# A change to a kernel

A Trainium2 kernel in raw Bass. Each change is traced through the code before it is run; then its result is given, and at the end why.

## The inputs

From the reference program:

~~~python
kernel_name = 'mk_recurrent_d1_jaxref_r4_7b965c'
~~~

The reference program's inputs, by name, type and shape:

~~~text
L0_attn_x: float32 [4, 1024, 256]
L0_attn_time_mix_k: float32 [256]
L0_attn_time_mix_v: float32 [256]
L0_attn_time_mix_r: float32 [256]
L0_attn_time_decay: float32 [256]
L0_attn_time_first: float32 [256]
L0_attn_Wk: float32 [256, 256]
L0_attn_Wv: float32 [256, 256]
L0_attn_Wr: float32 [256, 256]
L0_attn_Wo: float32 [256, 256]
L0_attn_ln_w: float32 [256]
L0_attn_ln_b: float32 [256]
L0_ffn_router_weight: float32 [8, 256]
L0_ffn_correction_bias: float32 [8]
L0_ffn_w_gate: float32 [8, 256, 128]
L0_ffn_w_up: float32 [8, 256, 128]
L0_ffn_w_down: float32 [8, 128, 256]
L0_ffn_sw_gate: float32 [256, 128]
L0_ffn_sw_up: float32 [256, 128]
L0_ffn_sw_down: float32 [128, 256]
~~~

## The kernel

This version passes the check below. Parts that the changes do not touch are left out, as marked.

~~~python
from contextlib import ExitStack
import concourse.bass as bass
from concourse import mybir
F32 = mybir.dt.float32
F32R = mybir.dt.float32r
BF16 = mybir.dt.bfloat16
I32 = mybir.dt.int32
U32 = mybir.dt.uint32
ALU = mybir.AluOpType
ACT = mybir.ActivationFunctionType
AX = mybir.AxisListType
ds = bass.ds
P = 128
BATCH, SEQ, C = 4, 1024, 256
TOKENS = BATCH * SEQ
KC = C // P
EXPERTS, INNER, TOPK = 8, 128, 2
TILES = TOKENS // P
GROUP = 512
GT = GROUP // P
GROUPS = TOKENS // GROUP
ROW = C + 2
SORTED_TILES = TOKENS * TOPK // P + EXPERTS
SORTED_ROWS = SORTED_TILES * P
EW = 2 * KC * INNER + C
SHARED = EXPERTS
LN_EPS = 1e-5
OUT_OF_RANGE = float(TOKENS * TOPK)
REMOVED = -1e30
XRING, YRING = 8, 8
# ... lines 31 to 43 left out
def gated_time_mix_kernel(nc, x, vectors, bias, router, wk_wo, wr_wv, expert_w, out):
    sorted_rows = nc.dram_tensor("sorted_rows", [SORTED_ROWS, ROW], F32).ap()
    expert_rows = nc.dram_tensor("expert_rows", [TOKENS * TOPK, C], F32).ap()
    x_tiles = x.rearrange("b (j p) c -> p (b j) c", p=P)
    out_tiles = out.rearrange("b (j p) c -> p (b j) c", p=P)
    expert_tiles = expert_rows.rearrange("(j p k) c -> p j (k c)", p=P, k=TOPK)
    with ExitStack() as ctx:
        def sb(name, shape, dt=F32):
            return ctx.enter_context(nc.sbuf_tensor(name, shape, dt))
        def sem(name):
            return ctx.enter_context(nc.semaphore(name))
        rows = sb("rows", [P, TILES, ROW])
        shared_out = sb("shared_out", [P, TILES * C])
        wx_hi = sb("wx_hi", [P, EXPERTS + 1, EW], F32R)
        wx_lo = sb("wx_lo", [P, EXPERTS + 1, EW], F32R)
# ... lines 59 to 66 stand in the diff
        mid_lo = sb("mid_lo", [P, 2, GROUP], F32R)
        xring = sb("xring", [P, XRING, ROW])
        pad_row = sb("pad_row", [P, ROW])
        dest = sb("dest", [P, XRING], U32)
        vec = sb("vec", [P, 7, KC])
        mk, mv, mr, v_decay, v_first, ln_w, ln_b = range(7)
        bias_sb = sb("bias_sb", [P, EXPERTS])
        router_f = sb("router_f", [P, KC, EXPERTS])
        decay = sb("decay", [P, KC])
        first = sb("first", [P, KC])
        stats = sb("stats", [P, TILES, 6])
        mean = sb("mean", [P, TILES])
        var = sb("var", [P, TILES])
        rstd = sb("rstd", [P, TILES])
        rstd2 = sb("rstd2", [P, TILES])
        tmp_a = sb("tmp_a", [P, TILES])
        tmp_b = sb("tmp_b", [P, TILES])
        ident = sb("ident", [P, P])
        before = sb("before", [P, P], BF16)
# ... lines 86 to 88 left out
        weight1 = sb("weight1", [P, TILES])
        weight2 = sb("weight2", [P, TILES])
# ... lines 91 to 95 left out
        scratch = sb("scratch", [P, 8196])
# ... lines 97 to 99 left out
        stage = scratch[:, 0:9 * EW].rearrange("p (e w) -> p e w", e=9)
        silu_g = scratch[:, 9 * EW:9 * EW + GROUP]
        h_shared = scratch[:, 9 * EW + GROUP:9 * EW + 2 * GROUP]
        GK = KC * GROUP
        z = scratch[:, 0:GK].rearrange("p (t c) -> p t c", t=GT)
        xt = [scratch[:, GK + h * KC * (GROUP + 1):GK + (h + 1) * KC * (GROUP + 1)].rearrange(
            "p (k t) -> p k t", k=KC) for h in range(2)]
        at = GK + 2 * KC * (GROUP + 1)
        diff = [scratch[:, at:at + GK], sb("diff_odd", [P, GK])[:]]
        mix_k = scratch[:, at + GK:at + 2 * GK]
        rwkv = scratch[:, at + 2 * GK:at + 3 * GK]
        y_new = scratch[:, at + 3 * GK:at + 4 * GK]
        r_gate = scratch[:, at + 4 * GK:at + 5 * GK]
# ... lines 113 to 126 stand in the diff
        rows_kept = sem("rows_kept")
        vec_in, router_in, shared_in = sem("vec_in"), sem("router_in"), sem("shared_in")
        attn_in, experts_in, wa_in = sem("attn_in"), sem("experts_in"), sem("wa_in")
        pads_out = sem("pads_out")
# ... lines 131 to 138 stand in the diff
        shared_w_set, params_set = sem("shared_w_set"), sem("params_set")
        dve_step = sem("dve_step")
        var_eps, root_set, norm_set = sem("var_eps"), sem("root_set"), sem("norm_set")
        rstd2_set = sem("rstd2_set")
        xn_set, t_done, thi_set, tlo_set = sem("xn_set"), sem("t_done"), sem("thi_set"), sem("tlo_set")
# ... lines 144 to 149 stand in the diff
        mix_k_set, mix_r_set, mix_v_set = sem("mix_k_set"), sem("mix_r_set"), sem("mix_v_set")
        k_hi_set, k_lo_set, k_done = sem("k_hi_set"), sem("k_lo_set"), sem("k_done")
        r_done, r_set, v_done = sem("r_done"), sem("r_set"), sem("v_done")
        scan_set, k_read, v_read, rwkv_set = sem("scan_set"), sem("k_read"), sem("v_read"), sem("rwkv_set")
        rwhi_set, rwlo_set, y_done = sem("rwhi_set"), sem("rwlo_set"), sem("y_done")
        last_set = sem("last_set")
        y_copied, s_set = sem("y_copied"), sem("s_set")
        e_t_done, e_hi_set, e_lo_set, e_gu_done = sem("e_t_done"), sem("e_hi_set"), sem("e_lo_set"), sem("e_gu_done")
        e_silu_set, e_h_set, e_ht_done = sem("e_silu_set"), sem("e_h_set"), sem("e_ht_done")
        e_hhi_set, e_hlo_set, e_down_done = sem("e_hhi_set"), sem("e_hlo_set"), sem("e_down_done")
        e_y_set = [sem("e_y_even_set"), sem("e_y_odd_set")]
        dest_set, scatter_ready = sem("dest_set"), sem("scatter_ready")
        part_set, routed_set, sum_set, silu_y_set = sem("part_set"), sem("routed_set"), sem("sum_set"), sem("silu_y_set")
        gated_set, out_set = sem("gated_set"), sem("out_set")
        block = ctx.enter_context(nc.Block())
        def f32(ap):
            return ap.bitcast(F32)
        @block.sync
        def _(sp):
# ... lines 169 to 179 left out
            sp.dma_start(sorted_rows.rearrange("(i p) c -> p i c", p=P),
                         pad_row[:].unsqueeze(1).to_broadcast([P, SORTED_TILES, ROW])).then_inc(pads_out, 16)
            for g in range(GROUPS):
                sp.wait_ge(scattered[g], 16 * TOPK * GT)
            sp.wait_ge(r_done, 2 * GROUPS)
            sp.wait_ge(v_done, 2 * GROUPS)
            def load_sorted(i, slot, reused):
                if reused:
                    sp.wait_ge(e_t_done, i - XRING + 1)
                    sp.wait_ge(dest_set, i - XRING + 1)
# ... lines 190 to 220 stand in the diff
            nc.gpsimd.memset(pad_row[:, C:C + 1], OUT_OF_RANGE).then_inc(pad_set, 1)
            nc.gpsimd.memset(pad_row[:, C + 1:C + 2], -1.0).then_inc(pad_set, 1)
            nc.gpsimd.memset(ident[:], 0.0).then_inc(const_set, 1)
            nc.gpsimd.memset(ones[:], 1.0).then_inc(const_set, 1)
# ... lines 225 to 239 left out
            def difference(g):
                b = g % 2
                pool.wait_ge(xt_set, 2 * g + 2)
                if g >= 2:
                    pool.wait_ge(mix_v_set, 2 * g - 2)
                if b == 1:
                    nc.gpsimd.tensor_copy(xt[1][:, :, 0:1], xt[0][:, :, GROUP:GROUP + 1]).then_inc(edge_set, 1)
                    pool.wait_ge(edge_set, g // 2 + 1)
                nc.gpsimd.tensor_tensor(diff[b].rearrange("p (k t) -> p k t", k=KC), xt[b][:, :, 1:GROUP + 1],
                                        xt[b][:, :, 0:GROUP], ALU.subtract).then_inc(diff_set, 1)
            def add_y(g):
                pool.wait_ge(scattered[g], 16 * TOPK * GT)
                pool.wait_ge(y_copied, 2 * g + 2)
                row = rows[:, g * GT:(g + 1) * GT, 0:C]
                nc.gpsimd.tensor_tensor(row, y_new.rearrange("p (t c) -> p t c", t=GT), row,
                                        ALU.add).then_inc(s_set, 1)
            pool.wait_ge(edge_zero, 1)
            difference(0)
            difference(1)
            pool.wait_ge(pads_out, 16)
# ... lines 260 to 275 stand in the diff
                pool.sem_inc(scatter_ready, 1)
                nc.gpsimd.indirect_dma_start(
                    expert_rows, bass.IndirectOffsetOnAxis(ap=dest[:, r:r + 1], axis=0),
                    yring[:, r % YRING, :], None, bounds_check=last_row,
                    oob_is_err=False).then_inc(yring_out[r % YRING], 16)
            last_row = pool.to_reg(TOKENS * TOPK - 1)
# ... lines 282 to 296 stand in the diff
            def shared_group(g, b, first_, last_):
                if not last_:
                    if not first_:
                        act.wait_ge(logit_done, g)
                        act.wait_ge(up_done, g)
                    t_hi(g + 1, 1 - b)
                act.wait_ge(xn_set, g * GT + GT)
                nc.scalar.copy(rows[:, ds(g * GT, GT), 0:C], x_norm[:, b * GT:(b + 1) * GT, :]).then_inc(rows_kept, 1)
# ... lines 305 to 307 left out
                nc.scalar.activation(silu_g, bank[:, 2, :], ACT.Silu).then_inc(silu_set, 1)
                if first_:
                    act.wait_ge(experts_in, 32)
                nc.scalar.copy(wx_hi[:, ds(g, 1)], stage[:, ds(g, 1)]).then_inc(experts_hi_set, 1)
                act.wait_ge(h_set, g + 1)
                nc.scalar.copy(mid_hi[:, b, :], h_shared).then_inc(hhi_set, 1)
                if not first_:
                    shared_store(g - 1)
            def shared_store(g):
                act.wait_ge(down_done, g + 1)
# ... lines 318 to 323 stand in the diff
            with act.Fori(0, (GROUPS - 2) // 2) as k:
# ... lines 325 to 337 stand in the diff
            def set_xt(g, b):
                act.wait_ge(zt_done, g + 1)
                for k in range(KC):
                    nc.scalar.activation(xt[b][:, k, 1:GROUP + 1], bank[:, k, :], ACT.Identity,
                                         bias=vec[:, ln_b, k:k + 1], scale=vec[:, ln_w, k:k + 1]).then_inc(xt_set, 1)
            def k_hi(g):
                act.wait_ge(mix_k_set, 2 * g + 2)
                nc.scalar.copy(in_hi[:, 0, :], mix_k).then_inc(k_hi_set, 1)
# ... lines 346 to 359 left out
            def mix_group(g, b, before_=True, before2=True, after1=True, after2=True):
# ... lines 361 to 372 left out
                if after1:
                    act.wait_ge(k_done, g + 1)
                    k_hi(g + 1)
                if before_:
# ... lines 377 to 382 stand in the diff
            set_z(1)
            act.wait_ge(logit_done, GROUPS)
            k_hi(0)
# ... lines 386 to 395 left out
            def step(s, u, half, peeled=False):
# ... lines 397 to 403 left out
                if has(1):
# ... lines 405 to 407 left out
                    nc.scalar.activation(silu_t[:, (u - 1) % 2, :], bank[:, 2 + (u - 1) % 2, 0:INNER],
                                         ACT.Silu).then_inc(e_silu_set, 1)
                if has(2):
                    act.wait_ge(e_ht_done, s - 1)
                    if has(4):
                        act.wait_ge(e_down_done, s - 3)
                    nc.scalar.copy(mid_hi[:, u % 2, 0:INNER], bank[:, 4 + u % 2, 0:INNER]).then_inc(e_hhi_set, 1)
                if has(3) and (u - 3) % 2 == 0:
                    act.wait_ge(e_down_done, s - 2)
                    if has(3 + YRING):
                        act.wait_ge(yring_out[(u - 3) % YRING], 2 * (s - 3 - (u - 3) % YRING))
# ... lines 419 to 434 stand in the diff
            scores, choice, best = et(1), et(2), et(3)
            half = EXPERTS // 2
            dve.wait_ge(score_set, 1)
            dve.wait_ge(vec_in, 32)
            link(nc.vector.tensor_tensor(choice, scores, bias_sb[:].unsqueeze(2).to_broadcast([P, EXPERTS, TILES]), ALU.add))
# ... lines 440 to 462 left out
            small = route_tmp[7].rearrange("p (x t) -> p x t", x=8)
            is_one, tmp = (et(8), et(9)), et(10)
            for n in range(TOPK):
                top = small[:, 0]
                link(nc.vector.tensor_reduce(top, best.rearrange("p e t -> p t e"), AX.X, ALU.max))
                link(nc.vector.tensor_tensor(tmp, best, top.unsqueeze(1).to_broadcast([P, EXPERTS, TILES]), ALU.is_equal))
                link(nc.vector.tensor_tensor(tmp, tmp, prefer, ALU.mult))
                link(nc.vector.tensor_reduce(top, tmp.rearrange("p e t -> p t e"), AX.X, ALU.max))
                link(nc.vector.tensor_tensor(is_one[n], tmp, top.unsqueeze(1).to_broadcast([P, EXPERTS, TILES]), ALU.is_equal))
                if n == 0:
# ... lines 473 to 486 stand in the diff
            dve.wait_ge(counted, 1)
            within, total = bank[:, 7, 0:ET], bank[:, 7, ET:2 * ET]
            link(nc.vector.tensor_tensor_scan(route_tmp[13], route_tmp[12], total, 0.0, ALU.mult, ALU.add))
            cnt = small[:, 5, 0:EXPERTS]
            tiles = small[:, 6, 0:EXPERTS]
            ends = small[:, 6, EXPERTS:2 * EXPERTS]
# ... lines 493 to 504 left out
            link(nc.vector.tensor_tensor(place, place, starts.unsqueeze(2).to_broadcast([P, EXPERTS, TILES]), ALU.add))
            for n, to in enumerate((place1, place2)):
                link(nc.vector.tensor_tensor(tmp, is_one[n], place, ALU.mult))
                link(nc.vector.tensor_reduce(small[:, 1 + n], tmp.rearrange("p e t -> p t e"), AX.X, ALU.add))
# ... lines 509 to 517 stand in the diff
                link(nc.vector.tensor_scalar(weight_at[:, lo:lo + n], small[:, 7, 0:n], float(EXPERTS - 1), float(EW),
                                             ALU.min, ALU.mult))
            dve.sem_inc(places_set, 1)
        @block.vector
        def _(dve):
            steps = [0]
            def link(ins):
                steps[0] += 1
# ... lines 526 to 538 stand in the diff
            link(nc.vector.tensor_tensor(tmp_a[:], stats[:, :, 1], stats[:, :, 4], ALU.subtract))
            link(nc.vector.tensor_tensor(tmp_a[:], tmp_a[:], tmp_a[:], ALU.mult))
            link(nc.vector.tensor_scalar(tmp_a[:], tmp_a[:], 0.25, None, ALU.mult))
            link(nc.vector.tensor_tensor(tmp_b[:], stats[:, :, 2], stats[:, :, 5], ALU.add))
            link(nc.vector.scalar_tensor_tensor(var[:], tmp_b[:], 1.0 / C, tmp_a[:], ALU.mult, ALU.add))
            def inverse_root(to, n):
                dve.wait_ge(root_set, n)
                link(nc.vector.reciprocal(to[:], tmp_b[:]))
                link(nc.vector.tensor_tensor(tmp_b[:], to[:], to[:], ALU.mult))
                link(nc.vector.tensor_tensor(tmp_b[:], tmp_b[:], tmp_a[:], ALU.mult))
                link(nc.vector.tensor_scalar(tmp_b[:], tmp_b[:], -0.5, 1.5, ALU.mult, ALU.add))
# ... lines 550 to 558 stand in the diff
                    dve.wait_ge(rows_kept, g - 1)
                for t in tiles:
                    nc.vector.tensor_scalar(x_norm[:, b * GT + t, :], rows[:, g * GT + t, 0:C],
                                            mean[:, ds(g * GT + t, 1)], rstd[:, ds(g * GT + t, 1)],
                                            ALU.subtract, ALU.mult).then_inc(xn_set, 1)
            def t_lo(g, b):
                dve.wait_ge(thi_set, g + 1)
                nc.vector.tensor_tensor(in_lo[:, b, :], bank[:, 0:2, :].rearrange("p a c -> p (a c)"),
                                        f32(in_hi[:, b, :]), ALU.subtract).then_inc(tlo_set, 1)
            def shared_group(g, b, first_, last_, xn_ahead=True):
# ... lines 569 to 579 left out
                nc.vector.tensor_tensor(h_shared, bank[:, 3, :], silu_g, ALU.mult).then_inc(h_set, 1)
                if xn_ahead:
                    set_xn(g + 2, b, range(GT // 2, GT))
                dve.wait_ge(hhi_set, g + 1)
                if not first_:
                    dve.wait_ge(down_done, g)
# ... lines 586 to 604 stand in the diff
                shared_group(2 * k + 2, 0, False, False)
# ... lines 606 to 615 stand in the diff
                    nc.vector.scalar_tensor_tensor(to[:, cols], diff[b][:, cols], vec[:, which, k:k + 1],
                                                   xt[b][:, k, 0:GROUP], ALU.mult, ALU.add).then_inc(done, 1)
            def k_lo(g):
# ... lines 619 to 624 stand in the diff
                    dve.wait_ge(v_done, 2 * g + k + 1)
                    cols = slice(k * GROUP, (k + 1) * GROUP)
                    nc.vector.tensor_tensor(rwkv[:, cols], rwkv[:, cols], bank[:, 4 + k, :],
                                            ALU.mult).then_inc(v_read, 1)
                for k in range(KC):
# ... lines 630 to 632 left out
                    nc.vector.tensor_tensor(rwkv[:, cols], rwkv[:, cols], r_gate[:, cols],
                                            ALU.mult).then_inc(rwkv_set, 1)
# ... lines 635 to 638 left out
            def scan(g, b, before_):
# ... lines 640 to 650 left out
                for k in range(KC):
                    cols = slice(k * GROUP, (k + 1) * GROUP)
                    nc.vector.scalar_tensor_tensor(rwkv[:, cols], rwkv[:, cols], first[:, k:k + 1],
                                                   bank[:, 2 + k, :], ALU.mult, ALU.add).then_inc(k_read, 1)
            def mix_group(g, b, before_=True, after1=True):
# ... lines 656 to 658 left out
                mixture(mix_v, mix_v_set, mv, g, b)
                if after1:
                    dve.wait_ge(diff_set, g + 2)
                    mixture(mix_k, mix_k_set, mk, g + 1, 1 - b)
# ... lines 663 to 672 stand in the diff
                mix_group(2 * k + 2, 0)
            mix_group(GROUPS - 1, 1, after1=False)
            finish_rwkv(GROUPS - 1)
            def step(s, u, half, peeled=False):
                def has(d):
                    return not peeled or 0 <= s - d < SORTED_TILES
                if has(0):
                    dve.wait_ge(e_hi_set, s + 1)
                    nc.vector.tensor_tensor(in_lo[:, u % 2, 0:C], bank[:, u % 2, 0:C], f32(in_hi[:, u % 2, 0:C]),
                                            ALU.subtract).then_inc(e_lo_set, 1)
# ... lines 683 to 688 left out
                if has(2):
                    dve.wait_ge(e_hhi_set, s - 1)
                    nc.vector.tensor_tensor(mid_lo[:, u % 2, 0:INNER], bank[:, 4 + u % 2, 0:INNER],
                                            f32(mid_hi[:, u % 2, 0:INNER]), ALU.subtract).then_inc(e_hlo_set, 1)
                if has(3):
# ... lines 694 to 697 left out
                    nc.vector.scalar_tensor_tensor(dest[:, slot:slot + 1], xring[:, slot, C + 1:C + 2],
                                                   my_place[:, ds(s - 3, 1)], xring[:, slot, C:C + 1],
                                                   ALU.is_equal, ALU.add).then_inc(dest_set, 1)
                if has(3) and (u - 3) % 2 == 1:
# ... lines 702 to 725 stand in the diff
            def product(out_ap, hi_l, lo_l, hi_r, lo_r, first_, last_, lolo=False):
                nc.tensor.matmul(out_ap, hi_l, hi_r, start=first_, stop=False)
                nc.tensor.matmul(out_ap, hi_l, lo_r, start=False, stop=False)
                if lolo:
                    nc.tensor.matmul(out_ap, lo_l, lo_r, start=False, stop=False)
                return nc.tensor.matmul(out_ap, lo_l, hi_r, start=False, stop=last_)
            def transposes(g, b):
                pe.wait_ge(xn_set, GT * (g + 1))
                for k in range(KC):
                    for t in range(GT):
                        mm = nc.tensor.transpose(bank[:, k, t * P:(t + 1) * P],
                                                 x_norm[:, b * GT + t, k * P:(k + 1) * P], ident[:])
                mm.then_inc(t_done, 1)
            def gate_up(g, b):
                pe.wait_ge(thi_set, g + 1)
                pe.wait_ge(tlo_set, g + 1)
                for n, done in ((0, gate_done), (1, up_done)):
                    for k in range(KC):
                        cols = slice((2 * k + n) * INNER, (2 * k + n + 1) * INNER)
                        tok = slice(k * GROUP, (k + 1) * GROUP)
                        mm = product(bank[:, 2 + n, :], wx_hi[:, SHARED, cols], wx_lo[:, SHARED, cols],
                                     in_hi[:, b, tok], in_lo[:, b, tok], k == 0, k == KC - 1)
                    mm.then_inc(done, 1)
            def down(g, b):
# ... lines 750 to 752 left out
                for t in range(GT):
                    tok = slice(t * P, (t + 1) * P)
                    mm = product(bank[:, 5 + t // 2, (t % 2) * C:(t % 2 + 1) * C],
                                 mid_hi[:, b, tok], mid_lo[:, b, tok],
                                 wx_hi[:, SHARED, EW - C:EW], wx_lo[:, SHARED, EW - C:EW], True, True)
                mm.then_inc(down_done, 1)
            def logits(g, b, first_):
                if not first_:
                    pe.wait_ge(logit_read, g)
# ... lines 762 to 769 stand in the diff
                    pe.wait_ge(thi_set, g + 1)
                    pe.wait_ge(tlo_set, g + 1)
                    transposes(g + 1, 1 - b)
                if not first_:
                    pe.wait_ge(silu_set, g)
                    pe.wait_ge(h_set, g)
# ... lines 776 to 780 left out
            pe.wait_ge(shared_w_set, 2)
            shared_group(0, 0, True, False)
            with pe.Fori(0, (GROUPS - 2) // 2) as k:
                shared_group(2 * k + 1, 1, False, False)
# ... lines 785 to 800 stand in the diff
                    tok = slice(k * GROUP, (k + 1) * GROUP)
                    mm = product(bank[:, 2 + d, :], wa_hi[:, 0, k, cols], wa_lo[:, 0, k, cols],
                                 in_hi[:, 0, tok], in_lo[:, 0, tok], k == 0, k == KC - 1)
                return mm
            def project(w, d, bank_no, mixed):
                for k in range(KC):
                    mm = nc.tensor.matmul(bank[:, bank_no, :], wa[:, w, k, d * P:(d + 1) * P],
                                          mixed[:, k * GROUP:(k + 1) * GROUP], start=k == 0, stop=k == KC - 1)
                return mm
            def y_out(g, pair):
                for t in range(2):
                    for k in range(KC):
                        tok = slice((2 * pair + t) * P, (2 * pair + t + 1) * P)
                        mm = product(bank[:, 7 if pair == 0 else 0, t * C:(t + 1) * C],
# ... lines 815 to 817 left out
            def mix_group(g, b, before_=True, before2=True, after1=True):
# ... lines 819 to 827 left out
                for d in range(KC):
                    mm = project_k(d)
                mm.then_inc(k_done, 1)
                for d in range(KC):
# ... lines 832 to 834 left out
                    project(0, d, 6, mix_r).then_inc(r_done, 1)
# ... lines 836 to 841 left out
                        y_out(g - 1, d)
                pe.wait_ge(mix_v_set, 2 * g + 2)
                if before_:
# ... lines 845 to 851 stand in the diff
            pe.wait_ge(down_free, GROUPS + 1)
            mix_group(0, 0, before_=False, before2=False)
            mix_group(1, 1, before2=False)
            with pe.Fori(0, (GROUPS - 4) // 2) as k:
# ... lines 856 to 876 left out
            def step(s, u, half, peeled=False):
                def has(d):
                    return not peeled or 0 <= s - d < SORTED_TILES
                if has(0):
# ... lines 881 to 884 left out
                    for k in range(KC):
                        mm = nc.tensor.transpose(bank[:, u % 2, k * P:(k + 1) * P],
                                                 xring[:, slot, k * P:(k + 1) * P], ident[:])
                    mm.then_inc(e_t_done, 1)
                if has(1):
# ... lines 890 to 894 left out
                    for k in range(KC):
                        tok = slice(k * P, (k + 1) * P)
                        mm = product(bank[:, 2 + b, 0:2 * INNER], in_hi[:, b, tok], in_lo[:, b, tok],
# ... lines 898 to 942 left out
~~~

## The check

Each version is built for the chip and then run in the instruction-level simulator with its race detector on. The run must end, and the outputs must be finite and agree with the reference within bounds. A version can fail by a data race, a semaphore race, a deadlock, NaN or inf, wrong values, a read of memory that it has not written, or a refusal by the build. The simulator fills memory that was never written with NaN and refuses most reads of bytes that still belong to an earlier tile. The race detector takes semaphore waits and drains, with what follows from them, as order. Queue order serves between TensorE's matmuls and transposes, except in the row-tile case below; on another engine it does not order a compute instruction's write after an earlier compute instruction's read, whatever the distance. It also counts as data races, when nothing orders them, two engines on one PSUM bank and 32-partition quadrant, reads included; two matmuls from different row tiles of one tiling mode into one bank and quadrant; and two Pool instructions in which different Q7 cores both read or both write the same 16 partitions, the cores being counted from each operand's start partition. A wait on an engine's compute instruction covers its earlier compute instructions. Most reads of SBUF or PSUM bytes last written under another tensor's name are refused, padding included.

## Change 1, to the kernel above

~~~diff
--- before.py
+++ after.py
@@ -59,8 +59,7 @@
         wa_hi = sb("wa_hi", [P, 2, KC, C], F32R)
         wa_lo = sb("wa_lo", [P, 2, KC, C], F32R)
         wa = sb("wa", [P, 2, KC, C])
-        wr_hi = sb("wr_hi", [P, KC, EXPERTS], F32R)
-        wr_lo = sb("wr_lo", [P, KC, EXPERTS], F32R)
+        wr = sb("wr", [P, KC, 2, EXPERTS], F32R)
         in_hi = sb("in_hi", [P, 2, KC * GROUP], F32R)
         in_lo = sb("in_lo", [P, 2, KC * GROUP], F32R)
         mid_hi = sb("mid_hi", [P, 2, GROUP], F32R)
@@ -113,14 +112,23 @@
         xring_flat = xring[:].rearrange("p r c -> p (r c)")
         mix_r, mix_v = xring_flat[:, 0:GK], xring_flat[:, GK:2 * GK]
         ET = EXPERTS * TILES
-        route_tmp = [scratch[:, at + GK + n * ET:at + GK + (n + 1) * ET] for n in range(15)]
+        extra = sb("extra", [P, 2, ET])
+        rwkv_parts, y_parts, v_parts = [[a[:, n * ET:(n + 1) * ET] for n in range(4)] for a in (rwkv, y_new, mix_v)]
+        route_tmp = {1: y_parts[0], 8: y_parts[1], 9: y_parts[2], 7: y_parts[3],
+                     2: rwkv_parts[0], 3: rwkv_parts[1], 4: rwkv_parts[2], 5: rwkv_parts[3],
+                     6: v_parts[0], 11: v_parts[1], 12: v_parts[2], 13: v_parts[3],
+                     10: extra[:, 0], 14: extra[:, 1]}
         logit = scratch[:, 9 * EW + 2 * GROUP:9 * EW + 2 * GROUP + ET]
+        logit_low = extra[:, 0, 0:GT * EXPERTS].rearrange("p (e t) -> p e t", e=EXPERTS)
         silu_t = scratch[:, 7172:7172 + 2 * INNER].rearrange("p (b i) -> p b i", b=2)
         h_t = scratch[:, 7172 + 2 * INNER:7172 + 4 * INNER].rearrange("p (b i) -> p b i", b=2)
         yring = scratch[:, 0:YRING * C].rearrange("p (r c) -> p r c", r=YRING)
-        y_pair = scratch[:, 0:4 * GK].rearrange("p (b t c) -> p b t c", b=2, t=GT)
-        x_again = scratch[:, 4 * GK:6 * GK].rearrange("p (b t c) -> p b t c", b=2, t=GT)
-        acc = scratch[:, 6 * GK:7 * GK].rearrange("p (t c) -> p t c", t=GT)
+        x_again = scratch[:, YRING * C:YRING * C + 6 * GK].rearrange("p (g t c) -> p g t c", g=6, t=GT)
+        x_again_last = scratch[:, 0:2 * GK].rearrange("p (g t c) -> p g t c", g=2, t=GT)
+        X_EARLY = 5
+        y_slots = [w[:].rearrange("p e w -> p (e w)").bitcast(F32)[:, 0:6 * GK].rearrange(
+            "p (n t c) -> p n t c", n=3, t=GT) for w in (wx_hi, wx_lo)]
+        acc = [xring_flat[:, b * GK:(b + 1) * GK].rearrange("p (t c) -> p t c", t=GT) for b in range(2)]
         x_norm = xring[:, :, 0:C]
         bank = ctx.enter_context(nc.psum_tensor("bank", [P, 8, GROUP], F32))
         x_in = [sem(f"x_in{c}") for c in range(4)]
@@ -131,8 +139,9 @@
         scattered = [sem(f"scattered{g}") for g in range(GROUPS)]
         xring_in = [sem(f"xring_in{r}") for r in range(XRING)]
         yring_out = [sem(f"yring_out{r}") for r in range(YRING)]
+        x_again_in = sem("x_again_in")
         y_in = [sem(f"y_in{b}") for b in range(2)]
-        out_out = [sem(f"out_out{b}") for b in range(2)]
+        out_out = sem("out_out")
         pad_set, const_set, edge_zero = sem("pad_set"), sem("const_set"), sem("edge_zero")
         attn_hi_set, attn_lo_set = sem("attn_hi_set"), sem("attn_lo_set")
         experts_hi_set, experts_lo_set = sem("experts_hi_set"), sem("experts_lo_set")
@@ -144,6 +153,7 @@
         gate_done, up_done, silu_set, h_set = sem("gate_done"), sem("up_done"), sem("silu_set"), sem("h_set")
         hhi_set, hlo_set, down_done, down_free = sem("hhi_set"), sem("hlo_set"), sem("down_done"), sem("down_free")
         logit_done, logit_read = sem("logit_done"), sem("logit_read")
+        logit_low_set = sem("logit_low_set")
         score_set, chosen_set, counted, places_set = sem("score_set"), sem("chosen_set"), sem("counted"), sem("places_set")
         z_set, zt_done, xt_set = sem("z_set"), sem("zt_done"), sem("xt_set")
         edge_set, diff_set = sem("edge_set"), sem("diff_set")
@@ -190,31 +200,35 @@
                 sp.dma_start(xring[:, slot, :], sorted_rows[ds(i * P, P), :]).then_inc(xring_in[slot], 16)
             for r in range(XRING):
                 load_sorted(r, r, False)
+            sp.wait_ge(s_set, GROUPS)
+            sp.dma_start(x_again[:, 0:X_EARLY].rearrange("p g t c -> p (g t) c"),
+                         x_tiles[:, 0:X_EARLY * GT, :]).then_inc(x_again_in, 16)
             with sp.Fori(0, SORTED_TILES // XRING - 1) as k:
                 for r in range(XRING):
                     load_sorted(k * XRING + XRING + r, r, True)
             for n in range(YRING):
                 sp.wait_ge(yring_out[n], 16 * (SORTED_TILES // YRING))
-            def load_group(g, b, reused):
-                if reused:
-                    sp.wait_ge(out_set, g - 1)
-                sp.dma_start(y_pair[:, b], expert_tiles[:, ds(g * GT, GT), :]).then_inc(y_in[b], 16)
-                if reused:
-                    sp.wait_ge(out_out[b], 8 * (g - b))
-                sp.dma_start(x_again[:, b], x_tiles[:, ds(g * GT, GT), :]).then_inc(y_in[b], 16)
-            def store_group(g, b):
+            def load_y(g, b, n):
+                sp.dma_start(y_slots[b][:, n], expert_tiles[:, ds(g * GT, GT), :]).then_inc(y_in[b], 16)
+            def store_group(g, b, from_):
                 sp.wait_ge(out_set, g + 1)
-                sp.dma_start(out_tiles[:, ds(g * GT, GT), :], x_again[:, b]).then_inc(out_out[b], 16)
-            load_group(0, 0, False)
-            load_group(1, 1, False)
-            with sp.Fori(0, GROUPS // 2 - 1) as k:
+                sp.dma_start(out_tiles[:, ds(g * GT, GT), :], from_).then_inc(out_out, 16)
+            sp.wait_ge(e_down_done, SORTED_TILES)
+            for g in range(6):
+                load_y(g, g % 2, g // 2)
+                if g == 1:
+                    sp.dma_start(x_again[:, 5], x_tiles[:, 5 * GT:6 * GT, :]).then_inc(x_again_in, 16)
+            for g in (6, 7):
+                sp.dma_start(x_again_last[:, g - 6], x_tiles[:, g * GT:(g + 1) * GT, :]).then_inc(x_again_in, 16)
+            for g in (6, 7):
+                sp.wait_ge(routed_set, GT * (g - 5))
+                load_y(g, g % 2, 0)
+            with sp.Fori(0, 3) as k:
                 for b in range(2):
-                    store_group(2 * k + b, b)
-                    load_group(2 * k + 2 + b, b, True)
+                    store_group(2 * k + b, b, x_again[:, ds(2 * k + b, 1)].rearrange("p g t c -> p (g t) c"))
             for b in range(2):
-                store_group(GROUPS - 2 + b, b)
-            for b in range(2):
-                sp.wait_ge(out_out[b], 16 * (GROUPS // 2))
+                store_group(6 + b, b, x_again_last[:, b])
+            sp.wait_ge(out_out, 16 * GROUPS)
         @block.gpsimd
         def _(pool):
             nc.gpsimd.memset(pad_row[:, 0:C], 0.0).then_inc(pad_set, 1)
@@ -260,16 +274,17 @@
             pool.wait_ge(places_set, 3)
             pool.wait_ge(rows_kept, GROUPS)
             for g in range(GROUPS):
+                if g >= 2:
+                    add_y(g - 2)
+                if 1 <= g < GROUPS - 1:
+                    difference(g + 1)
                 for t in range(g * GT, (g + 1) * GT):
                     for place in (place1, place2):
                         nc.gpsimd.indirect_dma_start(
                             sorted_rows, bass.IndirectOffsetOnAxis(ap=place[:, t:t + 1], axis=0),
                             rows[:, t, :], None).then_inc(scattered[g], 16)
-                if 1 <= g < GROUPS - 1:
-                    difference(g + 1)
-                if g >= 1:
-                    add_y(g - 1)
-            add_y(GROUPS - 1)
+            for g in range(GROUPS - 2, GROUPS):
+                add_y(g)
             def scatter(i, r, first_half):
                 pool.wait_ge(e_y_set[r % 2], first_half)
                 pool.wait_ge(dest_set, i + 1)
@@ -282,15 +297,24 @@
             with pool.Fori(0, SORTED_TILES // XRING) as k:
                 for r in range(XRING):
                     scatter(k * XRING + r, r, k * (XRING // 2) + r // 2 + 1)
+            for g in range(GROUPS):
+                to = x_again[:, g] if g < 6 else x_again_last[:, g - 6]
+                pool.wait_ge(x_again_in, 16 * max(1, g - 3))
+                pool.wait_ge(gated_set, g + 1)
+                nc.gpsimd.tensor_tensor(to, to, acc[g % 2], ALU.add).then_inc(out_set, 1)
         @block.scalar
         def _(act):
             act.dma_start(vec[:], vectors).then_inc(vec_in, 16)
             act.dma_start(bias_sb[:], bias).then_inc(vec_in, 16)
             act.dma_start(router_f[:], router).then_inc(router_in, 16)
             act.sem_inc(down_free, 1)
-            for n in range(2):
+            act.wait_ge(vec_in, 32)
+            nc.scalar.activation(decay[:], vec[:, v_decay, :], ACT.Sigmoid).then_inc(params_set, 1)
+            nc.scalar.activation(first[:], vec[:, v_first, :], ACT.Exp).then_inc(params_set, 1)
+            def root(n):
                 act.wait_ge(var_eps, n + 1)
                 nc.scalar.activation(tmp_b[:], tmp_a[:], ACT.Sqrt).then_inc(root_set, 1)
+            root(0)
             def t_hi(g, b):
                 act.wait_ge(t_done, g + 1)
                 nc.scalar.copy(in_hi[:, b, :], bank[:, 0:2, :]).then_inc(thi_set, 1)
@@ -318,6 +342,7 @@
                 act.wait_ge(attn_lo_set, 1)
                 nc.scalar.copy(shared_out[:, ds(g * GT * C, GT * C)], bank[:, 5:7, :]).then_inc(down_free, 1)
             t_hi(0, 0)
+            root(1)
             act.wait_ge(attn_in, 16)
             nc.scalar.copy(wa_hi[:], attn_stage).then_inc(attn_hi_set, 1)
             shared_group(0, 0, True, False)
@@ -325,13 +350,10 @@
                 shared_group(2 * k + 1, 1, False, False)
                 shared_group(2 * k + 2, 0, False, False)
             shared_group(GROUPS - 1, 1, False, True)
+            act.wait_ge(logit_read, GROUPS)
+            act.wait_ge(h_set, GROUPS)
+            nc.scalar.activation(route_tmp[1], logit, ACT.Sigmoid).then_inc(score_set, 1)
             shared_store(GROUPS - 1)
-            act.wait_ge(logit_read, GROUPS)
-            act.wait_ge(experts_lo_set, EXPERTS)
-            nc.scalar.activation(route_tmp[1], logit, ACT.Sigmoid).then_inc(score_set, 1)
-            act.wait_ge(vec_in, 32)
-            nc.scalar.activation(decay[:], vec[:, v_decay, :], ACT.Sigmoid).then_inc(params_set, 1)
-            nc.scalar.activation(first[:], vec[:, v_first, :], ACT.Exp).then_inc(params_set, 1)
             def set_z(g):
                 for t in range(GT):
                     nc.scalar.mul(z[:, t, :], rows[:, g * GT + t, 0:C], rstd2[:, ds(g * GT + t, 1)]).then_inc(z_set, 1)
@@ -377,6 +399,7 @@
                     copy_y(g - 1, 1, not before2)
             act.wait_ge(rstd2_set, 1)
             act.wait_ge(rows_kept, GROUPS)
+            act.wait_ge(experts_lo_set, EXPERTS)
             set_z(0)
             set_xt(0, 0)
             act.wait_ge(zt_done, 1)
@@ -419,16 +442,32 @@
                     nc.scalar.copy(yring[:, (u - 3) % YRING, :], bank[:, 6, 0:C]).then_inc(e_y_set[0], 1)
             act.wait_ge(v_done, 2 * GROUPS)
             run_steps(act, step)
-            def gate_group(g, b):
-                act.wait_ge(y_in[b], 16 * g + 32 - 16 * b)
+            def gate_silu(g, b):
+                act.wait_ge(sum_set, g + 1)
+                nc.scalar.activation(acc[b], acc[b], ACT.Silu).then_inc(silu_y_set, 1)
+            def gate_part(g, b, n, reused):
+                act.wait_ge(y_in[b], 8 * (g - b) + 16)
+                if reused:
+                    act.wait_ge(out_set, g - 1)
                 for t in range(GT):
-                    nc.scalar.mul(y_pair[:, b, t, 0:C], y_pair[:, b, t, 0:C],
+                    nc.scalar.mul(acc[b][:, t, :], y_slots[b][:, ds(n, 1), t, 0:C].rearrange("p n c -> p (n c)"),
                                   weight1[:, ds(g * GT + t, 1)]).then_inc(part_set, 1)
-                act.wait_ge(sum_set, g + 1)
-                nc.scalar.activation(acc, acc, ACT.Silu).then_inc(silu_y_set, 1)
-            with act.Fori(0, GROUPS // 2) as k:
-                for b in range(2):
-                    gate_group(2 * k + b, b)
+            gate_part(0, 0, 0, False)
+            gate_part(1, 1, 0, False)
+            gate_silu(0, 0)
+            gate_part(2, 0, 1, True)
+            gate_silu(1, 1)
+            gate_part(3, 1, 1, True)
+            gate_silu(2, 0)
+            gate_part(4, 0, 2, True)
+            gate_silu(3, 1)
+            gate_part(5, 1, 2, True)
+            gate_silu(4, 0)
+            gate_part(6, 0, 0, True)
+            gate_silu(5, 1)
+            gate_part(7, 1, 0, True)
+            gate_silu(6, 0)
+            gate_silu(7, 1)
         def route(dve, link):
             def et(n):
                 return route_tmp[n].rearrange("p (e t) -> p e t", e=EXPERTS)
@@ -473,14 +512,6 @@
                     link(nc.vector.scalar_tensor_tensor(best, is_one[0], REMOVED, best, ALU.mult, ALU.add))
             chosen = route_tmp[11].bitcast(BF16)[:, 0:ET]
             nc.vector.tensor_tensor(chosen, route_tmp[8], route_tmp[9], ALU.add).then_inc(chosen_set, 1)
-            for n in range(TOPK):
-                link(nc.vector.tensor_tensor(tmp, is_one[n], scores, ALU.mult))
-                link(nc.vector.tensor_reduce(small[:, 1 + n], tmp.rearrange("p e t -> p t e"), AX.X, ALU.add))
-            link(nc.vector.tensor_tensor(small[:, 3], small[:, 1], small[:, 2], ALU.add))
-            link(nc.vector.tensor_scalar(small[:, 3], small[:, 3], 1e-20, None, ALU.add))
-            link(nc.vector.reciprocal(small[:, 4], small[:, 3]))
-            nc.vector.tensor_tensor(weight1[:], small[:, 1], small[:, 4], ALU.mult)
-            nc.vector.tensor_tensor(weight2[:], small[:, 2], small[:, 4], ALU.mult)
             keep = et(12)
             nc.vector.memset(keep[:, :, 1:TILES], 1.0)
             link(nc.vector.memset(keep[:, :, 0:1], 0.0))
@@ -509,9 +540,22 @@
                 nc.vector.tensor_copy(to[:], small[:, 1 + n]).then_inc(places_set, 1)
             nc.vector.tensor_copy(rows[:, :, C + 1], small[:, 2])
             nc.vector.tensor_scalar(rows[:, :, C], my_place[:, 0:TILES], 2.0, None, ALU.mult).then_inc(places_set, 1)
+        def route_rest(dve, link):
+            scores, tmp = route_tmp[1].rearrange("p (e t) -> p e t", e=EXPERTS), route_tmp[10].rearrange("p (e t) -> p e t", e=EXPERTS)
+            is_one = [route_tmp[n].rearrange("p (e t) -> p e t", e=EXPERTS) for n in (8, 9)]
+            small = route_tmp[7].rearrange("p (x t) -> p x t", x=8)
+            ends = small[:, 6, EXPERTS:2 * EXPERTS]
+            for n in range(TOPK):
+                link(nc.vector.tensor_tensor(tmp, is_one[n], scores, ALU.mult))
+                link(nc.vector.tensor_reduce(small[:, 1 + n], tmp.rearrange("p e t -> p t e"), AX.X, ALU.add))
+            link(nc.vector.tensor_tensor(small[:, 3], small[:, 1], small[:, 2], ALU.add))
+            link(nc.vector.tensor_scalar(small[:, 3], small[:, 3], 1e-20, None, ALU.add))
+            link(nc.vector.reciprocal(small[:, 4], small[:, 3]))
+            nc.vector.tensor_tensor(weight1[:], small[:, 1], small[:, 4], ALU.mult)
+            nc.vector.tensor_tensor(weight2[:], small[:, 2], small[:, 4], ALU.mult)
             after = route_tmp[14].rearrange("p (e t) -> p e t", e=EXPERTS)
-            for lo in (0, 32, 64):
-                n = min(32, SORTED_TILES - lo)
+            for lo in range(0, SORTED_TILES, TILES):
+                n = min(TILES, SORTED_TILES - lo)
                 link(nc.vector.tensor_tensor(after[:, :, 0:n], tile_no[:, lo:lo + n].unsqueeze(1).to_broadcast([P, EXPERTS, n]),
                                              ends.unsqueeze(2).to_broadcast([P, EXPERTS, n]), ALU.is_ge))
                 link(nc.vector.tensor_reduce(small[:, 7, 0:n], after[:, :, 0:n].rearrange("p e t -> p t e"), AX.X, ALU.add))
@@ -526,13 +570,18 @@
                 ins.then_inc(dve_step, 1)
                 dve.wait_ge(dve_step, steps[0])
             dve.wait_ge(router_in, 16)
-            link(nc.vector.tensor_copy(wr_hi[:], router_f[:]))
-            nc.vector.tensor_tensor(wr_lo[:], router_f[:], f32(wr_hi[:]), ALU.subtract).then_inc(shared_w_set, 1)
+            link(nc.vector.tensor_copy(wr[:, :, 0], router_f[:]))
+            nc.vector.tensor_tensor(wr[:, :, 1], router_f[:], f32(wr[:, :, 0]), ALU.subtract).then_inc(shared_w_set, 1)
             for c in range(4):
                 n = TILES // 4
                 dve.wait_ge(x_in[c], 16)
-                with dve.Fori(c * n, (c + 1) * n) as t:
+                for t in range(c * n, (c + 1) * n):
                     nc.vector.bn_stats(stats[:, t, :], rows[:, t, 0:C]).then_inc(norm_set, 1)
+                if c == 1:
+                    dve.wait_ge(shared_in, 16)
+                    link(nc.vector.tensor_copy(wx_hi[:, SHARED], stage[:, SHARED]))
+                    nc.vector.tensor_tensor(wx_lo[:, SHARED], stage[:, SHARED], f32(wx_hi[:, SHARED]),
+                                            ALU.subtract).then_inc(shared_w_set, 1)
             dve.wait_ge(norm_set, TILES)
             link(nc.vector.tensor_tensor(tmp_a[:], stats[:, :, 1], stats[:, :, 4], ALU.add))
             link(nc.vector.tensor_scalar(mean[:], tmp_a[:], 0.5, None, ALU.mult))
@@ -550,9 +599,12 @@
                 link(nc.vector.tensor_tensor(to[:], to[:], tmp_b[:], ALU.mult))
             nc.vector.tensor_scalar(tmp_a[:], var[:], LN_EPS, None, ALU.add).then_inc(var_eps, 1)
             inverse_root(rstd, 1)
-            link(nc.vector.tensor_tensor(tmp_a[:], var[:], rstd[:], ALU.mult))
-            link(nc.vector.tensor_tensor(tmp_a[:], tmp_a[:], rstd[:], ALU.mult))
-            link(nc.vector.tensor_scalar(tmp_a[:], tmp_a[:], LN_EPS, None, ALU.add))
+            def second_norm():
+                link(nc.vector.tensor_tensor(tmp_a[:], var[:], rstd[:], ALU.mult))
+                link(nc.vector.tensor_tensor(tmp_a[:], tmp_a[:], rstd[:], ALU.mult))
+                nc.vector.tensor_scalar(tmp_a[:], tmp_a[:], LN_EPS, None, ALU.add).then_inc(var_eps, 1)
+                inverse_root(rstd2, 2)
+                dve.sem_inc(rstd2_set, 1)
             def set_xn(g, b, tiles=range(GT), reused=True):
                 if reused:
                     dve.wait_ge(t_done, g - 1)
@@ -586,19 +638,15 @@
                 nc.vector.tensor_tensor(mid_lo[:, b, :], h_shared, f32(mid_hi[:, b, :]),
                                         ALU.subtract).then_inc(hlo_set, 1)
                 dve.wait_ge(logit_done, g + 1)
-                nc.vector.tensor_copy(
-                    logit.rearrange("p (e t) -> p e t", e=EXPERTS)[:, :, ds(g * GT, GT)],
-                    bank[:, 4, 0:GT * EXPERTS].rearrange("p (t e) -> p e t", e=EXPERTS)).then_inc(logit_read, 1)
+                parts = bank[:, 4, 0:GT * 2 * EXPERTS].rearrange("p (t h e) -> p h e t", h=2, e=EXPERTS)
+                nc.vector.tensor_copy(logit_low, parts[:, 1]).then_inc(logit_low_set, 1)
+                dve.wait_ge(logit_low_set, g + 1)
+                nc.vector.tensor_tensor(logit.rearrange("p (e t) -> p e t", e=EXPERTS)[:, :, ds(g * GT, GT)],
+                                        parts[:, 0], logit_low, ALU.add).then_inc(logit_read, 1)
             set_xn(0, 0, reused=False)
             set_xn(1, 1, reused=False)
-            dve.sem_inc(var_eps, 1)
-            inverse_root(rstd2, 2)
-            dve.sem_inc(rstd2_set, 1)
-            dve.wait_ge(shared_in, 16)
-            link(nc.vector.tensor_copy(wx_hi[:, SHARED], stage[:, SHARED]))
-            nc.vector.tensor_tensor(wx_lo[:, SHARED], stage[:, SHARED], f32(wx_hi[:, SHARED]),
-                                    ALU.subtract).then_inc(shared_w_set, 1)
             t_lo(0, 0)
+            second_norm()
             shared_group(0, 0, True, False)
             with dve.Fori(0, (GROUPS - 4) // 2) as k:
                 shared_group(2 * k + 1, 1, False, False)
@@ -606,10 +654,6 @@
             shared_group(GROUPS - 3, 1, False, False)
             shared_group(GROUPS - 2, 0, False, False, xn_ahead=False)
             shared_group(GROUPS - 1, 1, False, True, xn_ahead=False)
-            dve.wait_ge(experts_lo_set, EXPERTS)
-            nc.vector.memset(xt[0][:, :, 0:1], 0.0).then_inc(edge_zero, 1)
-            route(dve, link)
-            dve.wait_ge(params_set, 2)
             def mixture(to, done, which, g, b):
                 for k in range(KC):
                     cols = slice(k * GROUP, (k + 1) * GROUP)
@@ -619,6 +663,14 @@
                 dve.wait_ge(k_hi_set, g + 1)
                 nc.vector.tensor_tensor(in_lo[:, 0, :], mix_k, f32(in_hi[:, 0, :]),
                                         ALU.subtract).then_inc(k_lo_set, 1)
+            dve.wait_ge(experts_lo_set, EXPERTS)
+            nc.vector.memset(xt[0][:, :, 0:1], 0.0).then_inc(edge_zero, 1)
+            route(dve, link)
+            dve.wait_ge(params_set, 2)
+            dve.wait_ge(diff_set, 1)
+            mixture(mix_k, mix_k_set, mk, 0, 0)
+            mixture(mix_r, mix_r_set, mr, 0, 0)
+            k_lo(0)
             def finish_rwkv(g):
                 for k in range(KC):
                     dve.wait_ge(k_read, 2 * g + k + 1)
@@ -663,10 +715,7 @@
                     dve.wait_ge(r_done, 2 * g + 2)
                     mixture(mix_r, mix_r_set, mr, g + 1, 1 - b)
                     k_lo(g + 1)
-            dve.wait_ge(diff_set, 1)
-            mixture(mix_k, mix_k_set, mk, 0, 0)
-            mixture(mix_r, mix_r_set, mr, 0, 0)
-            k_lo(0)
+            route_rest(dve, link)
             mix_group(0, 0, before_=False)
             with dve.Fori(0, (GROUPS - 2) // 2) as k:
                 mix_group(2 * k + 1, 1)
@@ -702,24 +751,24 @@
                     dve.wait_ge(e_down_done, s - 2)
                     nc.vector.tensor_copy(yring[:, (u - 3) % YRING, :], bank[:, 7, 0:C]).then_inc(e_y_set[1], 1)
             run_steps(dve, step)
-            def gate_group(g, b):
+            def gate_sum(g, b, n):
                 for t in range(GT):
                     dve.wait_ge(part_set, g * GT + t + 1)
-                    nc.vector.scalar_tensor_tensor(acc[:, t, :], y_pair[:, b, t, C:2 * C],
-                                                   weight2[:, ds(g * GT + t, 1)], y_pair[:, b, t, 0:C],
+                    nc.vector.scalar_tensor_tensor(acc[b][:, t, :], y_slots[b][:, n, t, C:2 * C],
+                                                   weight2[:, g * GT + t:g * GT + t + 1], acc[b][:, t, :],
                                                    ALU.mult, ALU.add).then_inc(routed_set, 1)
                 dve.wait_ge(routed_set, g * GT + GT)
-                flat = acc.rearrange("p t c -> p (t c)")
-                nc.vector.tensor_tensor(flat, flat, shared_out[:, ds(g * GT * C, GT * C)], ALU.add).then_inc(sum_set, 1)
+                flat = acc[b].rearrange("p t c -> p (t c)")
+                nc.vector.tensor_tensor(flat, flat, shared_out[:, g * GT * C:(g + 1) * GT * C], ALU.add).then_inc(sum_set, 1)
+            def gate_product(g, b):
                 dve.wait_ge(silu_y_set, g + 1)
-                nc.vector.tensor_tensor(acc, acc, rows[:, ds(g * GT, GT), 0:C], ALU.mult).then_inc(gated_set, 1)
-                dve.wait_ge(gated_set, g + 1)
-                nc.vector.tensor_tensor(x_again[:, b], x_again[:, b], acc, ALU.add).then_inc(out_set, 1)
-                dve.wait_ge(out_set, g + 1)
+                nc.vector.tensor_tensor(acc[b], acc[b], rows[:, g * GT:(g + 1) * GT, 0:C], ALU.mult).then_inc(gated_set, 1)
             dve.wait_ge(s_set, GROUPS)
-            with dve.Fori(0, GROUPS // 2) as k:
-                for b in range(2):
-                    gate_group(2 * k + b, b)
+            for g in range(GROUPS):
+                gate_sum(g, g % 2, g // 2 % 3)
+                if g >= 1:
+                    gate_product(g - 1, (g - 1) % 2)
+            gate_product(GROUPS - 1, 1)
         @block.tensor
         def _(pe):
             pe.wait_ge(const_set, 6)
@@ -762,8 +811,10 @@
                 for t in range(GT):
                     for k in range(KC):
                         tok = slice(k * GROUP + t * P, k * GROUP + (t + 1) * P)
-                        mm = product(bank[:, 4, t * EXPERTS:(t + 1) * EXPERTS], in_hi[:, b, tok], in_lo[:, b, tok],
-                                     wr_hi[:, k, :], wr_lo[:, k, :], k == 0, k == KC - 1, lolo=True)
+                        out_ap = bank[:, 4, t * 2 * EXPERTS:(t + 1) * 2 * EXPERTS]
+                        both = wr[:, k].rearrange("p h e -> p (h e)")
+                        nc.tensor.matmul(out_ap, in_hi[:, b, tok], both, start=k == 0, stop=False)
+                        mm = nc.tensor.matmul(out_ap, in_lo[:, b, tok], both, start=False, stop=k == KC - 1)
                 mm.then_inc(logit_done, 1)
             def shared_group(g, b, first_, last_):
                 if not last_:
@@ -785,16 +836,17 @@
                 shared_group(2 * k + 2, 0, False, False)
             shared_group(GROUPS - 1, 1, False, True)
             down(GROUPS - 1, 1)
+            def z_transposes(g):
+                pe.wait_ge(z_set, GT * (g + 1))
+                for k in range(KC):
+                    for t in range(GT):
+                        mm = nc.tensor.transpose(bank[:, k, t * P:(t + 1) * P], z[:, t, k * P:(k + 1) * P], ident[:])
+                mm.then_inc(zt_done, 1)
+            z_transposes(0)
             pe.wait_ge(chosen_set, 1)
             chosen = route_tmp[11].bitcast(BF16)[:, 0:ET]
             nc.tensor.matmul(bank[:, 7, 0:ET], before[:], chosen, start=True, stop=True)
             nc.tensor.matmul(bank[:, 7, ET:2 * ET], ones[:], chosen, start=True, stop=True).then_inc(counted, 1)
-            def z_transposes(g):
-                pe.wait_ge(z_set, GT * (g + 1))
-                for k in range(KC):
-                    for t in range(GT):
-                        mm = nc.tensor.transpose(bank[:, k, t * P:(t + 1) * P], z[:, t, k * P:(k + 1) * P], ident[:])
-                mm.then_inc(zt_done, 1)
             def project_k(d):
                 for k in range(KC):
                     cols = slice(d * P, (d + 1) * P)
@@ -845,7 +897,6 @@
                     pe.wait_ge(v_read, 2 * g)
                 for d in range(KC):
                     project(1, d, 4 + d, mix_v).then_inc(v_done, 1)
-            z_transposes(0)
             pe.wait_ge(attn_lo_set, 1)
             pe.wait_ge(wa_in, 16)
             pe.wait_ge(logit_read, GROUPS)
~~~

### Trace

1. Hunks in order.
- `wr_hi`/`wr_lo` become one `wr` [P,2,2,8].
- `extra` [P,2,256] is added. `route_tmp` moves to quarters of `y_new`, `rwkv`, `mix_v` and to `extra`. `x_again`, `x_again_last`, `y_slots` (over `wx_hi`/`wx_lo`) and `acc` (over `xring`) are redefined.
- Semaphores: `x_again_in` and `logit_low_set` are new, and `out_out` becomes single.
- SP: early load of x for groups 0-4, then y loads, late x loads and stores.
- Pool: scatters move after `add_y`/`difference`, and a final add into x is appended.
- ACT: `decay`/`first` move first, the roots are split, the sigmoid comes earlier, and there is a new gate pipeline.
- DVE: `route` is split with `route_rest`, the shared weight split moves to c == 1, `second_norm` is a function, the logit sum takes two instructions, and the gate is split.
- PE: logits use a 16-column operand, and `z_transposes(0)` moves earlier.

2. Space. Printed tensors: rows 33024, shared_out 32768, wx 55296, wa 12288, wr 128, in 16384, mid 8192, xring 8256, pad_row 1032, small ones about 1736, ident, before and weights 1024, scratch 32784, diff_odd 4096, extra 2048. The total is about 209056 bytes. The usable space is about 208 KiB, so about 3,800 bytes remain for the hidden constants. Their declarations are left out, so the total cannot be closed. A few vectors of 256 to 1024 bytes would fit.

3. Logits. Does the 16-column form compute the same sum? For each t, k=0 starts with `in_hi`, then adds `in_lo`; k=1 adds both and stops. Columns h=0 hold x·wr_hi and h=1 hold x·wr_lo, so their sum has all four products. Each start clears bits of bank 4, but the earlier t group is already complete, and its data stays. Output columns are 4·16=64. DVE copies `parts[:, 1]` to `logit_low`, waits `logit_low_set` g+1, then adds one PSUM and one SBUF input, which is legal. Overwriting `logit_low` at the next g follows `logit_done` g+2, which PE gives after `wait_ge(logit_read, ...)` for the earlier group or later. With the whole chain g=0, 3, 7, the write is ordered.

4. Routing buffers. at=3076, `rwkv` is 5124..6148, `y_new` 6148..7172, `mix_v` is xring_flat 1024..2048. Does the sigmoid into 6148..6404 hit live staging? That is the SHARED stage slot (6144..6912), read by DVE before norms; `act.wait_ge(h_set, GROUPS)` covers it. `route_tmp[7]` lies over `silu_g`, whose last reader is the `h_set` instruction, also covered through `score_set`. `rwkv` quarters overlap stages 6 and 7 and the first words of the SHARED slot, and DVE waits `experts_lo_set` 8 and `score_set`. `v_parts` overlie `x_norm`: PE's transposes precede `logit_done` 8, and ACT's copy precedes `score_set`.

5. What does `route_rest` still need? It needs parts 1, 8, 9, 7 and `extra`. Between the two halves DVE writes only `mix_k`, `mix_r` and `in_lo`. `y_new` is next written by ACT after `y_done` of group 0, which needs rwkv of group 0, later on DVE. The unlinked copies reading `small[:, 2]` are covered by the waits of `link` before the first reduce. Loops: lo=0,32,64 with n=32,32,8, inside 32 columns.

6. Norms. ACT: `root(0)` waits `var_eps` 1; `t_hi(0,0)`; `root(1)` waits 2. DVE: `set_xn` twice, `t_lo(0,0)` waits `thi_set` 1, then `second_norm` increments to 2 and waits `root_set` 2. There is no cycle. `shared_w_set` still reaches 2. The place where the shared DMA is issued is left out.

7. PE reorder. `z_transposes(0)` waits `z_set` 4, which ACT gives after `experts_lo_set` 8, incremented before DVE's `route`. DVE's wait on `counted` then resolves. Banks 0 and 1 had their last readers, `t_hi(7)` and `t_lo(7)`, before `gate_up(7)`. No deadlock.

8. Pool order. Trips: g=0 scatter; g=1 difference(2), scatter; g=2 add_y(0), difference(3), scatter; g=6 add_y(4), difference(7), scatter; g=7 add_y(5), scatter; then add_y(6), add_y(7). The sequence of adds and differences is the old one, and every `scattered[g]` is issued before its wait.

9. Early x load. `x_again[:, 0:5]` is words 2048..7168, below `silu_t` at 7172 and above `yring` (0..2048). `s_set` 8 follows y of group 7, hence the last reads of rwkv, diff, xt and `y_new`. Where ACT copies y of group 7 is left out.

10. Reuse of weights. `sp.wait_ge(e_down_done, SORTED_TILES)` covers PE's last reads of `wx_hi`/`wx_lo`. 6·1024=6144 words fit in 6912. Each slot is 4·512 words, matching `expert_tiles`.

11. Do the counts on `y_in` name one DMA? SP runs `for g in range(6): load_y(g, g % 2, g // 2)` with no wait inside. So groups 0, 2 and 4 are all in flight with `.then_inc(y_in[0], 16)`, and 1, 3, 5 with `y_in[1]`. ACT runs `act.wait_ge(y_in[b], 8 * (g - b) + 16)`: 16 for g=0, 32 for g=2, 48 for g=4. The wait for 16 is meant for slot 0, yet increments of groups 2 and 4 can help fill it. The Trainium skill's DMA page says that completion is not FIFO per issuing engine, and that two in-flight DMAs on one semaphore can satisfy the earlier count before the earlier data landed. Nothing between issues closes this. Before the change the two DMAs of a `load_group` were waited on together (32 at g=0) and the next pair followed `out_set`.

12. `x_again_in` has the same form. Loads of x for 5, 6 and 7 follow without a wait on the first; Pool waits 16 for g=0..4, 32 for g=5, 48 for g=6. The wait for 32 can be met by the increments of the loads for 6 and 7. 64 is the total of all four loads. `out_out` is waited only at 128, so it is sound.

13. Remaining gate code. Reload of slot 0 for g=6 waits `routed_set` 4, after both readers of group 0. `acc[b]` reuse waits `out_set` g-1. `x_again_last` follows all `yring_out` counts. These are ordered apart from the loads.

14. Weighing. Arithmetic, routing overlays and the queue order hold on the printed lines. The fault met first is ACT's wait of 16 on `y_in[0]` with three DMAs outstanding on it, then the same on `x_again_in`. It is present on every schedule as an ambiguous wait, while stale data arises only on some. The forecast is a semaphore race report; a data race on `y_slots` is its close relative.

Verdict before the run: it fails with a semaphore race (chance of passing: 12 in 100).

### Result

The version failed with a semaphore race.

~~~text
SemaphoreRace: Activation (I-1268) waits for semaphore $137 y_in0 >= 16, which can be met by SP (I-204) (incremented it to 16) and also by SP (I-209) (incremented it to 48): on hardware the wait may pass after either.
~~~

## Trying a fix

Step 11 found it: Activation (I-1268) is `gate_part` of group 0 waiting `y_in[0]` >= 16, while SP (I-204) is likely group 0's load and SP (I-209) group 4's. Step 12 names the same slip on `x_again_in`. Every load needs its own semaphore.

~~~diff
--- before.py
+++ after.py
@@ -140,6 +140,6 @@
         xring_in = [sem(f"xring_in{r}") for r in range(XRING)]
         yring_out = [sem(f"yring_out{r}") for r in range(YRING)]
-        x_again_in = sem("x_again_in")
-        y_in = [sem(f"y_in{b}") for b in range(2)]
+        x_again_in = [sem(f"x_again_in{n}") for n in range(4)]
+        y_in = [sem(f"y_in{g}") for g in range(GROUPS)]
         out_out = sem("out_out")
         pad_set, const_set, edge_zero = sem("pad_set"), sem("const_set"), sem("edge_zero")
@@ -203,5 +203,5 @@
             sp.wait_ge(s_set, GROUPS)
             sp.dma_start(x_again[:, 0:X_EARLY].rearrange("p g t c -> p (g t) c"),
-                         x_tiles[:, 0:X_EARLY * GT, :]).then_inc(x_again_in, 16)
+                         x_tiles[:, 0:X_EARLY * GT, :]).then_inc(x_again_in[0], 16)
             with sp.Fori(0, SORTED_TILES // XRING - 1) as k:
                 for r in range(XRING):
@@ -210,5 +210,5 @@
                 sp.wait_ge(yring_out[n], 16 * (SORTED_TILES // YRING))
             def load_y(g, b, n):
-                sp.dma_start(y_slots[b][:, n], expert_tiles[:, ds(g * GT, GT), :]).then_inc(y_in[b], 16)
+                sp.dma_start(y_slots[b][:, n], expert_tiles[:, ds(g * GT, GT), :]).then_inc(y_in[g], 16)
             def store_group(g, b, from_):
                 sp.wait_ge(out_set, g + 1)
@@ -218,7 +218,7 @@
                 load_y(g, g % 2, g // 2)
                 if g == 1:
-                    sp.dma_start(x_again[:, 5], x_tiles[:, 5 * GT:6 * GT, :]).then_inc(x_again_in, 16)
+                    sp.dma_start(x_again[:, 5], x_tiles[:, 5 * GT:6 * GT, :]).then_inc(x_again_in[1], 16)
             for g in (6, 7):
-                sp.dma_start(x_again_last[:, g - 6], x_tiles[:, g * GT:(g + 1) * GT, :]).then_inc(x_again_in, 16)
+                sp.dma_start(x_again_last[:, g - 6], x_tiles[:, g * GT:(g + 1) * GT, :]).then_inc(x_again_in[g - 4], 16)
             for g in (6, 7):
                 sp.wait_ge(routed_set, GT * (g - 5))
@@ -300,5 +300,5 @@
             for g in range(GROUPS):
                 to = x_again[:, g] if g < 6 else x_again_last[:, g - 6]
-                pool.wait_ge(x_again_in, 16 * max(1, g - 3))
+                pool.wait_ge(x_again_in[max(0, g - 4)], 16)
                 pool.wait_ge(gated_set, g + 1)
                 nc.gpsimd.tensor_tensor(to, to, acc[g % 2], ALU.add).then_inc(out_set, 1)
@@ -447,5 +447,5 @@
                 nc.scalar.activation(acc[b], acc[b], ACT.Silu).then_inc(silu_y_set, 1)
             def gate_part(g, b, n, reused):
-                act.wait_ge(y_in[b], 8 * (g - b) + 16)
+                act.wait_ge(y_in[g], 16)
                 if reused:
                     act.wait_ge(out_set, g - 1)
~~~

Each of the eight y loads and four x loads now has one semaphore, and its reader waits for that load's full 16, so no other DMA can meet the wait. Nine semaphores are added; counting the declarations printed after number 137 suggests they fit below 256. No SBUF is added. The main risk is a data race or wrong value elsewhere in this large change that the first report hid. Chance of passing: 77 in 100.

The patched version passed the check.

The pass confirms that separate semaphores cure the fault. The patched version was not run on a chip. No overlap is given up, and the `x_again_in` hunks were not tested alone. "Every load needs its own semaphore" is too strong: groups 6 and 7 wait for `routed_set` before their loads, so they could reuse the semaphores of groups 0 and 1. The counts in the message bear out that I-204 and I-209 are those loads: on `y_in0` the first increment, to 16, is group 0's load, and the third, to 48, is group 4's.

## Why change 1 failed

The deciding rule is on the Trainium skill's DMA page: each engine of a DMA adds its part when its own share lands, so a shared count does not name a DMA. A DMA's increment that a wait leaves out is safe only when it is ordered after the wait or after the increments counted. Before the change, the next loads followed `out_set`, and so the wait.

A chip can be harmed too, by ACT scaling stale `y_slots`. The page reports such stale reads on trn2; this kernel was not run on a chip.

The trace in hindsight. Step 11 decided it, and its lines and counts hold.

Step 12 lists the wait for 32 as ambiguous on `x_again_in`. The message does not name this fault. The patched version is free of it: four semaphores, each waited at 16.

The pass settles the space total left open in step 2 and, in the simulator, the unseen ACT copy of y in step 9. Both rested on left-out lines, as did the shared DMA's place in step 6.

To carry over. When a prefetch is deepened so that several DMAs are in flight, check each intermediate wait: any DMA that it leaves out and that increments its semaphore must be ordered after the wait or after the increments that it counts, or else have another semaphore. A wait for the total of all of them is sound.
